# A change to a kernel

A Trainium2 kernel in raw Bass. Each change is traced through the code before it is run; then its result is given, and at the end why.

## The inputs

From the reference program:

~~~python
kernel_name = 'mk_seq_postln_d2_jaxref_r8_7d7fbb'
~~~

The reference program's inputs, by name, type and shape:

~~~text
L0_attn_x: float32 [4, 512, 256]
L0_attn_q_kernel: float32 [256, 256]
L0_attn_k_kernel: float32 [256, 64]
L0_attn_v_kernel: float32 [256, 64]
L0_attn_out_kernel: float32 [256, 256]
L0_ffn_router_w: float32 [8, 256]
L0_ffn_gate_up_proj: float32 [8, 256, 1024]
L0_ffn_down_proj: float32 [8, 512, 256]
L0_ffn_shared_gate_w: float32 [256, 512]
L0_ffn_shared_up_w: float32 [256, 512]
L0_ffn_shared_down_w: float32 [512, 256]
L1_attn_W_qkv: float32 [768, 256]
L1_attn_b_qkv: float32 [768]
L1_attn_W_out: float32 [256, 256]
L1_attn_b_out: float32 [256]
L1_ffn_w_up_q: int32 [1024, 256]
L1_ffn_w_up_scale: float32 [1024, 4]
L1_ffn_b_up: float32 [1024]
L1_ffn_w_up_lora_a: float32 [256, 16]
L1_ffn_w_up_lora_b: float32 [16, 1024]
L1_ffn_w_down_q: int32 [256, 1024]
L1_ffn_w_down_scale: float32 [256, 16]
L1_ffn_b_down: float32 [256]
L1_ffn_w_down_lora_a: float32 [1024, 16]
L1_ffn_w_down_lora_b: float32 [16, 256]
~~~

## The kernel

This version passes the check below. Parts that the changes do not touch are left out, as marked.

~~~python
from contextlib import ExitStack
import numpy as np
import concourse.bass as bass
from concourse import mybir
F32 = mybir.dt.float32
BF16 = mybir.dt.bfloat16
I32 = mybir.dt.int32
U32 = mybir.dt.uint32
ALU = mybir.AluOpType
ACT = mybir.ActivationFunctionType
AX = mybir.AxisListType
P = 128
B = 4
S = 512
C = 256
NC_ = C // P
NT = S // P
TT = B * NT
NH = 16
HD = C // NH
KV0 = 4
QK0 = C + KV0 * HD
QKV0 = C + 2 * KV0 * HD
E = 8
FE = 512
NF = FE // P
MT = TT + E - 1
HID = 1024
NK = HID // P
RANK = 16
BLOCK = 64
HG = NH // 4
STACK = 6 * HD
UNITS = 3
WIDE = 4
OPENING = ("max", 0)
LN_EPS = 1e-5
RMS_EPS = 1e-6
NEG = -1e30
MAXES = [(qt, h, 4 // (qt + 1) if qt < 2 else 1) for half in range(2) for qt in range(NT)
         for h in range(NH // 2 * half, NH // 2 * (half + 1), 4 // (qt + 1) if qt < 2 else 1)]
A_START = """X0 X1 Q0 Q1 Q2 Q3 rp0 rp1 +X0 +X1 V0 T0 rp2 T1 T2 +Q0 +Q1 +Q2 +Q3 +rp0 +rp1 +rp2"""
A_FIRST = """.rw0 | | | | | +T0 .F0 | >X0 | +T1 | +T2 | .F1 | >X1 | | | .F2 | | |"""
A_SECOND = """-F3 .V0 +Q0 | -P0 | -P1 +Q1 | +Q2 | +Q3 | .F0 +rp0 +rp1 +rp2 | -N0 -N1 | -R0 -Sg0 | -Sg1
-Sg2 -Sg3 | +T0 -Su0 .F1 | +T1 +T2 | -Su1 -Su2 | -Su3 | .F2 | -D0 | -D1 |"""
A_THIRD = """-F3 .V0 +X0 +X1 | +Q0 -P0 | -P1 | +Q1 | +Q2 | .F0 +Q3 +rp0 +rp1 +rp2 | -N0 -N1 | | -Sg0
-Sg1 -R0 -Sg2 -Sg3 | -Su0 .F1 | +T0 | +T1 +T2 -Su1 | -Su2 | -Su3 .F2 | -D0 | -D1 |"""
A_LAST = """.V0 -F3 | | -P0 | -P1 | | .F0 | -N0 | -N1 | -R0 | .F1 | | | | .F2 | | |"""
A_END = """-F3 =Sg0 =Sg1 -P0 -P1 =Sg2 =Sg3 =Su0 -N0 -N1 =Su1 -R0 =Su2 RK0 =Su3 rs0 =D0 -Sg0 =D1 ID0 re0 -Sg1 -Su0 -Su1"""
C_START = """Wb0 Wat0 Wat1 Wat2 *Sg2 *Sg3 *Su2 *Su3 Wq0 Wq1 Wq2 Wo0 cL0 cL1 cE0 *D0 *D1 cX0 cX1 +cL0 +cL1 cQ0 cQ1 cK0 cQ2
cK1 cQ3 cK2 cV0 cK3 cV1 +cE0 Wu0 Wu1 Wu2 Wu3 +cX0 +cX1 +cQ0 +cK0 m m m m +cQ1 +cK1 m m m m m m +cQ2 +cK2 m m m m m m
+cQ3 +cK3 m m m m m m m m m m m m m m m m m m Wd0 m m Wd1 m m Wd2 m m Wd3 m m m m cm0 +cV0 cM0 +cV1"""
C_FIRST = """Wul0 Wdl0 +m +m | Wul1 Wdl1 +m +m +m | Wul2 Wdl2 +m +m +m | Wul3 Wdl3 +m +m +m | .cF0 +m +m | +m +m +m +m | +m +m +m +m
| +m +m +m +m | .cF1 +m +m | +m +m +m +m | +m +m +m +m | +m +m +m +m +m | .cF2 +m +m +m +m | +cm0 +cM0 | >cL0 | >cL1 >cE0 |"""
C_SECOND = """-cF3 +cX0 | -cP0 +cX1 +cQ0 | +cK0 -cP1 +cQ1 | +cK1 +cQ2 | .cF0 +cQ3 +cK2 =cO0 +cK3 | +cV0 +cV1 =cO1
| -cN0 -cN1 -cH0 -cH1 >cL0 | -cH2 -cH3 >cL1 >cE0 +m +m +m +m -cH4 +m +m | .cF1 -cH5 +m +m -cH6 +m +m +m
-cH7 +m | +m +m +m | +m +m +m -cD0 +m +m +m | +m +m -cD1 +m +m +m +m | .cF2 +m +m +m -cD2 +m +m | +m
+m +m +m +m +m +m +m +m +m +m +m | +cm0 +cM0 -cD3 |  |"""
C_THIRD = """-cF3 +cX0 | -cP0 +cX1 +cQ0 | +cK0 -cP1 +cQ1 | +cK1 +cQ2 | .cF0 +cQ3 +cK2 =cO0 +cK3 | +cV0 +cV1 =cO1
| -cN0 -cN1 -cH0 -cH1 | -cH2 -cH3 +m +m +m +m -cH4 +m +m | .cF1 -cH5 +m +m +m -cH6 +m +m +m +m | +m
-cH7 | +m +m +m +m -cD0 +m +m +m | +m +m -cD1 +m +m +m | .cF2 +m +m -cD2 +m +m +m | +m +m +m +m +m
+m +m +m +m +m +m +m +m | +cm0 +cM0 -cD3 |  |"""
C_LAST = """-cF3 | -cP0 | -cP1 | =cO0 | .cF0 =cO1 -cN0 -cN1 | -cH0 -cH1 | -cH2 | -cH3 | .cF1 -cH4 | -cH5 |  |
-cH6 | .cF2 -cH7 | -cD0 | -cD1 | -cO0 |"""
C_END = """-cF3 =cD2 -cP0 -cP1 =cD3 -cN0 -cI0 -cI1 -cI2 -cI3 -cI4 -cN1 -cI5 -cI6 -cI7 =cO1 -cI8 -cI9
-cI10 -cI11 -cD0 -cI12 -cI13 -cD1 -cI14 -cI15 -cO0 -cD2 -cD3 -cO1"""
DVE_ONLY = ("rp", "rs", "re", "V", "F", "cF", "cK", "cL", "cE", "cm", "cO")
# ... lines 68 to 98 left out
def a_order():
    return (expand(A_START, 0, [0]) + attention_order([A_FIRST, A_SECOND, A_THIRD, A_LAST], "att")
            + expand(A_END, B, [0]))
def c_order():
    return (expand(C_START, 0, [0]) + attention_order([C_FIRST, C_SECOND, C_THIRD, C_LAST], "catt")
            + expand(C_END, B, [0]))
def post_ln_layers(nc, ins, out):
    a_steps, c_steps = a_order(), c_order()
    shared = [s for s in a_steps + c_steps if "att" not in s[0] and s[0] not in DVE_ONLY and s[:2] != OPENING]
    unit_no = {s: n for n, s in enumerate(shared)}
    with ExitStack() as ctx:
        words = (nc.sbuf_bytes_remaining() if callable(nc.sbuf_bytes_remaining) else nc.sbuf_bytes_remaining) // 32 * 8 - 8
        arena = ctx.enter_context(nc.sbuf_tensor("arena", [P, words], F32))
        ps = ctx.enter_context(nc.psum_tensor("ps", [P, 8, 512], F32))
        top = [0]
        def place(shape, dt=F32):
            n = int(np.prod(shape)) * (2 if dt == BF16 else 4)
            n = (n + 31) // 32 * 8
            at = top[0]
            top[0] += n
            assert top[0] <= words, (top[0] * 4, words * 4)
            ap = arena[:, at:at + n]
            if dt != F32:
                ap = ap.bitcast(dt)
            ap = ap[:, 0:int(np.prod(shape))]
            if len(shape) > 1:
                names = "abcd"[:len(shape)]
                ap = ap.rearrange(f"p ({' '.join(names)}) -> p {' '.join(names)}",
                                  **{x: s for x, s in zip(names[1:], shape[1:])})
            return ap
# ... lines 129 to 146 left out
        top[0] = dn_at
        q_stack = place([2, NH, S], BF16)
        assert top[0] <= after_dn
        top[0] = after_dn
# ... lines 151 to 193 left out
        top[0] = zone
# ... lines 195 to 223 left out
        top[0] = zone_end
        w1_qkv = place([NC_, 3 * C])
        w1_o = place([NC_, C])
        w_up = place([NC_, HID])
        w_dn = place([NK, C])
# ... lines 229 to 249 left out
        top[0] = gu_at
# ... lines 251 to 255 left out
        top[0] = dn_at
# ... lines 257 to 259 left out
        top[0] = zone
        bv_b = place([C])
        bo_b = place([C])
        bd_b = place([C])
        yrow = place([NT, C])
        c_x_t = place([NC_, S])
        c_a_t = place([NC_, S])
        c_x3_t = place([NC_, S])
        y2 = place([NT, C])
        mneg = place([NT, NH])
        mparts = place([NT, 2, NH], BF16)
        m_t = place([S], BF16)
        cattn = place([S])
        cresid = place([S])
        cresid_first = c_x3_t[:, 0, :]
        assert top[0] <= zone_end, (top[0], zone_end)
        top[0] = raw_at
        cparts = place([2, 3, S], BF16)
        qf = [place([S])]
        cprobs = place([2, 4, S])
        co_sb = place([HG, S])
        assert top[0] <= raw_end
        top[0] = raw_end
        qf += [place([S])]
        assert top[0] <= small_at, (top[0], small_at)
        top[0] = end_a
        qscr = nc.dram_tensor("q_stacks_dram", [B, 2, 6, P, S], BF16).ap()
        kscr = nc.dram_tensor("k_stack_dram", [B, 6, KV0 * HD, S], BF16).ap()
        cscr = nc.dram_tensor("stacks_dram", [B, 2, 2, 6, P, S], BF16).ap()
        xs_dram = nc.dram_tensor("xs_dram", [TT * P, C], F32).ap()
        yg_dram = nc.dram_tensor("yg_dram", [MT * P, C], F32).ap()
        def sem(name):
            return ctx.enter_context(nc.semaphore(name))
# ... lines 293 to 342 left out
        s_bias = sem("layer1_bias_loaded")
        deq = sem("dequantised")
        bqk_ready = sem("qk_bias_ready")
        gathered = [sem(f"rows_gathered{i}") for i in range(2)]
        x2_ready = sem("x2_ready")
        cparts_ready = sem("cparts_ready")
        cs_scr = [sem(f"cparts_in_dram{i}") for i in range(2)]
        cs_stack = [[sem(f"cstacks_loaded{h}{i}") for i in range(2)] for h in range(2)]
        m_parts = sem("max_parts_ready")
        s_m = sem("max_rows_loaded")
        pool_parts = sem("pool_parts_chain")
        kones = sem("k_ones_ready")
        x3_ready = sem("x3_ready")
# ... lines 356 to 363 left out
        def yrow_of(b):
            return c_a_t.rearrange("p c (h n) -> p (c h) n", n=C) if b == 1 else yrow
        def h_of(b, f):
            if b < B - 1:
                return h_t[:, f, :]
            return h_last[:, f, :] if f < NF // 2 else hid_t[:, f - NF // 2, :]
        def qk_columns(i):
            return slice(C, QK0) if i == 0 else slice(P * (i - 1), P * i)
        def qk_width(i):
            return KV0 * HD if i == 0 else P
        def bank(step):
            return ps[:, 8 - UNITS + unit_no[step] % UNITS, :]
        def take(pe, step):
            if step[:2] == OPENING:
                if step[2] >= WIDE:
                    pe.wait_ge(max_free[step[2] % WIDE], step[2] // WIDE)
                return ps[:, step[2] % WIDE, :]
            u = unit_no[step]
            if u >= UNITS:
                pe.wait_ge(unit_free[u % UNITS], u // UNITS)
            return ps[:, 8 - UNITS + u % UNITS, :]
        def filled(eng, step):
            if step[:2] == OPENING:
                eng.wait_ge(max_full[step[2] % WIDE], step[2] // WIDE + 1)
                return ps[:, step[2] % WIDE, :]
            u = unit_no[step]
            eng.wait_ge(unit_full[u % UNITS], u // UNITS + 1)
            return ps[:, 8 - UNITS + u % UNITS, :]
        def consumed(eng, step):
            if step[:2] == OPENING:
                eng.wait_ge(max_free[step[2] % WIDE], step[2] // WIDE + 1)
                return
            u = unit_no[step]
            eng.wait_ge(unit_free[u % UNITS], u // UNITS + 1)
        def full_of(step):
            if step[:2] == OPENING:
                return max_full[step[2] % WIDE]
            return unit_full[unit_no[step] % UNITS]
        def free_of(step):
            if step[:2] == OPENING:
                return max_free[step[2] % WIDE]
            return unit_free[unit_no[step] % UNITS]
        block = ctx.enter_context(nc.Block())
        head0, headc = NT * HG, NT * HG
        @block.sync
        def _(sp):
            x_rows = ins["x"].rearrange("b (t p) c -> b p t c", p=P)
            sp.dma_start(ident, ins["ident"]).then_inc(s_ident, 16)
            sp.dma_start(x_sb[:, 0:NT, :], x_rows[0]).then_inc(s_x[0], 16)
# ... lines 413 to 426 left out
            def layer0_parts(b, i):
                w = qk_width(i)
                for j in range(3):
                    if i == 0:
                        dst, src = kscr[b], parts[0:w, 0, 0:3 - j, :]
                    else:
                        dst, src = qscr[b, i - 1], parts[0:w, i % 2, j:j + 1, :].to_broadcast([w, 3 - j, S])
                    sp.dma_start(dst[(0, 3, 5)[j]:(3, 5, 6)[j]].rearrange("r p n -> p r n"), src).then_inc(s_scr[i % 2], 16)
# ... lines 435 to 452 left out
            def gate_up_load(experts):
                for e in experts:
                    sp.dma_start(gu[:, e, :, :], ins["gate_up_proj"][e].rearrange("(c p) n -> p c n", p=P))\
                      .then_inc(s_gu, 16)
            def xs_store(b):
                sp.wait_ge(xs_ready, b + 1)
                sp.dma_start(xs_dram[S * b:S * (b + 1), :].rearrange("(t p) c -> p t c", p=P), xs).then_inc(s_xs, 16)
# ... lines 460 to 492 left out
            def y_store(j, half):
                sp.wait_ge(y_sb, j + 1)
                sp.dma_start(yg_dram[bass.ds(j * P, P), :], yg[:, half, :]).then_inc(y_st[half], 16)
# ... lines 496 to 502 left out
            for dst, src in ((bv_b, ins["b_qkv"][2 * C:3 * C]), (bo_b, ins["b_out"]), (bd_b, ins["b_down"])):
                sp.dma_start(dst, src.rearrange("(a n) -> a n", a=1).to_broadcast([P, C])).then_inc(s_bias, 16)
            sp.dma_start(k_one_rows, ins["bf16_ones"]).then_inc(kones, 16)
            for step in c_steps:
                n, b, i = step
                if n == "cK":
                    half, of_k = i // 2, i % 2
                    sp.wait_ge(cparts_ready, 4 * b + i + 1)
                    for j in range(3):
                        if of_k:
                            dst = cscr[b, 1, half, (0, 3, 5)[j]:(3, 5, 6)[j]]
                            src = cparts[:, 1, 0:3 - j, :]
                        else:
                            dst = cscr[b, 0, half, (0, 3, 5)[j]:(3, 5, 6)[j]]
                            src = cparts[:, 0, j:j + 1, :].to_broadcast([P, 3 - j, S])
                        sp.dma_start(dst.rearrange("r p n -> p r n"), src).then_inc(cs_scr[of_k], 16)
                    if of_k:
                        if b >= 2 and half == 0:
                            sp.wait_ge(pv_done, head0 * B + headc * (b - 1))
                        for t, dst in ((0, cq_stack), (1, ck_stack)):
                            sp.wait_ge(cs_scr[t], 48 * (2 * b + half + 1))
                            sp.dma_start(dst[0:STACK, b % 2, NH // 2 * half:NH // 2 * (half + 1), :],
                                         cscr[b, t, half].rearrange("r (d h) n -> (r d) h n", d=HD))\
                              .then_inc(cs_stack[half][b % 2], 16)
                elif n == "cM":
                    consumed(sp, step)
                    for j in range(2):
# ... lines 530 to 537 left out
        def _(pe):
            def transposes(step, pieces):
                dst = take(pe, step)
                for col, src, idn, rows in pieces:
                    n = src.shape[0]
                    last = nc.tensor.transpose(dst[0:rows, col:col + n], src, idn)
                last.then_inc(full_of(step), 1)
            def products(step, groups):
                dst = take(pe, step)
                for (rows, lo, hi), pairs in groups:
                    for n, (a, w) in enumerate(pairs):
                        last = nc.tensor.matmul(dst[0:rows, lo:hi], a, w, start=(n == 0), stop=(n == len(pairs) - 1))
                last.then_inc(full_of(step), 1)
            def cols(t):
                return slice(P * t, P * (t + 1))
            def shared_expert(step):
                n, b, i = step
                if n == "D":
                    for f in range(NF):
                        consumed(pe, ("Su", b, f))
                    products(step, [((P, C * t, C * (t + 1)), [(h_of(b, f)[:, cols(2 * i + t)], s_down[:, f, :])
                                                              for f in range(NF)]) for t in range(2)])
                else:
                    pe.wait_ge(s_w1, 48)
                    w = s_gate if n == "Sg" else s_up
                    products(step, [((P, 0, S), [(w[:, c, cols(i)], x1_of[b][:, c, :]) for c in range(2)])])
            def xg_turn(j, half, n, i):
                pe.wait_ge(xg_in[half], 16 * (i + 1))
                if n:
                    pe.wait_ge(xgt_sb, j)
                for c in range(2):
                    last = nc.tensor.transpose(ps[:, 4, cols(c)], xg[:, half, cols(c)], ident)
                last.then_inc(xgt_ps, 1)
# ... lines 571 to 646 left out
            def gate_or_up(j, half, n, up, e):
                if not up:
                    pe.wait_ge(xgt_sb, j + 1)
                    if n >= 2:
                        pe.wait_ge(h_done, j - 1)
                for c in range(2):
                    last = nc.tensor.matmul(ps[:, 2 * half + up, :], xg_t[:, half, c, :],
                                            gu[:, e, c, FE * up:FE * (up + 1)], start=(c == 0), stop=(c == 1))
                last.then_inc(u_full if up else g_full, 1)
            def h_turn(j, half, n):
                pe.wait_ge(h_done, j + 1)
                if n:
                    pe.wait_ge(ht_sb, j)
                for f in range(NF):
                    last = nc.tensor.transpose(ps[:, 5, cols(f)], hh[:, half, cols(f)], ident)
                last.then_inc(ht_ps, 1)
            def down(j, half, n, e):
                pe.wait_ge(ht_sb, j + 1)
                if n >= 2:
                    pe.wait_ge(y_sb, j - 1)
                for f in range(NF):
                    last = nc.tensor.matmul(ps[:, 6 + half, 0:C], hh_t[:, half, f, :], dn[:, e, f, :],
                                            start=(f == 0), stop=(f == NF - 1))
                last.then_inc(y_full, 1)
            def expert(j):
                return pe.value_load(ej_i[0:1, bass.ds(j, 1)], min_val=0, max_val=E - 1)
# ... lines 673 to 679 left out
            def tile_body(j, half, n, i, last=0):
                if last < 2:
                    e1 = expert(j + 1)
                    gate_or_up(j + 1, 1 - half, n + 1, 0, e1)
                h_turn(j, half, n)
                if last < 1:
                    xg_turn(j + 2, half, n + 2, i)
                if last < 2:
                    gate_or_up(j + 1, 1 - half, n + 1, 1, e1)
                down(j, half, n, expert(j))
# ... lines 690 to 699 left out
            for step in c_steps:
# ... lines 701 to 792 left out
                elif n == "cP":
                    pe.wait_ge(cat_ready, 2 * (b + 1))
                    products(step, [((P, C * t, C * (t + 1)),
                                     [(c_a_t[:, c, cols(2 * i + t)], w1_o[:, c, :]) for c in range(2)])
                                    for t in range(2)])
                elif n == "cH":
                    consumed(pe, ("cN", b, 0))
                    consumed(pe, ("cN", b, 1))
                    products(step, [((P, 0, S), [(w_up[:, c, cols(i)], c_x3_t[:, c, :]) for c in range(2)])])
                elif n == "cI":
                    half, k = i // NK, i % NK
                    consumed(pe, ("cN", b, half))
                    tok = slice(C * half, C * half + C)
# ... lines 806 to 811 left out
        def _(act):
            copy = ACT.Copy
            for step in a_steps:
                n, b, i = step
                if n == "Q":
# ... lines 817 to 821 left out
                    nc.scalar.activation(rot[:, i, C:QK0], src[:, C:QK0], ACT.Square, accum_out=ss[:, 1, i:i + 1])
                    nc.scalar.activation(qkv[:, i, :], src[:, 0:QKV0], copy).then_inc(free_of(step), 1)
                elif n == "T":
                    if 3 * b + i >= 2:
                        act.wait_ge(s_scr[i % 2], 96 * b if i == 0 else 48 * b if i == 1 else 96 * b + 48)
                    src = filled(act, step)
                    w = qk_width(i)
                    nc.scalar.activation(parts[0:w, i % 2, 0, :], src[0:w, :], copy).then_inc(part1, 1)
                elif n == "attS":
                    if head0 * b + i >= 2:
# ... lines 832 to 837 left out
                elif n == "attP" and i % NT == NT - 1:
                    act.wait_ge(pv_done, head0 * b + i + 1)
                    if b and i == NT - 1:
                        act.wait_ge(at_ready, 2 * b)
                    nc.scalar.activation(o_sb[:, i // NT, :], ps[:, 4, :], copy).then_inc(o_evac, 1)
                elif n in ("X", "N"):
                    dst = {"X": x_t, "N": x1_of[b]}[n]
                    src = filled(act, step).rearrange("p (t c n) -> p t c n", t=2, c=2)
                    nc.scalar.activation(dst[:, :, 2 * P * i:2 * P * (i + 1)].rearrange("p c (t n) -> p t c n", t=2),
                                         src, copy).then_inc(free_of(step), 1)
                elif n == "R":
                    act.wait_ge(topped, 2 * b + 1)
                    nc.scalar.activation(score_e, top8[:, :, 0], ACT.Exp, scale=-1.0).then_inc(exp_sc, 1)
                elif n == "Sg":
                    src = filled(act, step)
                    if 0 < b < B - 1 and i == 0:
                        filled(act, ("D", b - 1, 0))
                        filled(act, ("D", b - 1, 1))
                    nc.scalar.activation(h_of(b, i), src, ACT.Silu).then_inc(free_of(step), 1)
            def silu_tile(j, half, n):
                act.wait_ge(g_full, j + 1)
                if n >= 2:
                    act.wait_ge(h_done, j - 1)
                nc.scalar.activation(sg[:, half, :], ps[:, 2 * half, :], ACT.Silu).then_inc(sg_ready, 1)
            def ht_tile(j, half, n):
                act.wait_ge(ht_ps, j + 1)
                if n >= 2:
                    act.wait_ge(y_full, j - 1)
                nc.scalar.activation(hh_t[:, half, :, :].rearrange("p f n -> p (f n)"), ps[:, 5, :], copy)\
                  .then_inc(ht_sb, 1)
# ... lines 868 to 878 left out
            for step in c_steps:
                n, b, i = step
                if n == "Sg":
                    nc.scalar.activation(h_of(b, i), filled(act, step), ACT.Silu).then_inc(free_of(step), 1)
                elif n in ("Wq", "Wo"):
                    dst = w1_qkv[:, :, 2 * P * i:2 * P * (i + 1)] if n == "Wq" else w1_o
                    src = filled(act, step).rearrange("p (r c n) -> p r c n", r=2, c=2)
                    nc.scalar.activation(dst.rearrange("p c (r n) -> p r c n", r=2), src, copy).then_inc(free_of(step), 1)
                elif n == "Wu":
                    c, half = i // 2, i % 2
                    nc.scalar.activation(w_up[:, c, 512 * half:512 * half + 512], filled(act, step), copy)\
                      .then_inc(free_of(step), 1)
                elif n == "Wd":
                    nc.scalar.activation(w_dn[:, 2 * i:2 * i + 2, :].rearrange("p r n -> p (r n)"), filled(act, step), copy)\
                      .then_inc(free_of(step), 1)
                elif n == "cL" and b == 0 and i == 0:
                    act.wait_ge(y_full, MT)
                    for r in range(2):
                        last = nc.scalar.activation(cv_aug[:, r, :, :, HD:2 * HD].rearrange("p t h d -> p (t h) d"),
                                                    ones[:, 0:NT * NH].unsqueeze(2).to_broadcast([P, NT * NH, HD]), copy)
                    last.then_inc(v_ones, 1)
                elif n in ("cX", "cN"):
                    dst = {"cX": c_x_t, "cN": c_x3_t}[n]
                    src = filled(act, step).rearrange("p (t c n) -> p t c n", t=2, c=2)
                    nc.scalar.activation(dst[:, :, 2 * P * i:2 * P * (i + 1)].rearrange("p c (t n) -> p t c n", t=2),
                                         src, copy).then_inc(free_of(step), 1)
                elif n == "cQ":
                    src = filled(act, step)
                    if 4 * b + i >= 2:
                        act.wait_ge(cparts_ready, 4 * b + i - 1)
                    consumed(act, ("Wb", 0, 0))
                    act.wait_ge(bqk_ready, 1)
                    if 4 * b + i >= 2:
                        act.wait_ge(cs_scr[i % 2], 48 * ((4 * b + i) // 2))
                    for dst in (qf[i % 2], cparts[:, i % 2, 0, :]):
                        w = 2 * (i % 2) + i // 2
                        last = nc.scalar.activation(dst, src, ACT.Identity, bias=b_qk[:, w:w + 1],
                                                    scale=1.0 if i % 2 else 0.25)
                    last.then_inc(free_of(step), 1)
                elif n == "cattS":
                    kt = i % NT
# ... lines 920 to 925 left out
                elif n == "cM":
                    src = filled(act, step).bitcast(BF16)
                    if b:
                        act.wait_ge(s_m, 32 * b)
                    nc.scalar.activation(m_t[0:2 * NH, :], src[0:2 * NH, 0:S], copy).then_inc(free_of(step), 1)
                elif n == "cI":
                    half, k = i // NK, i % NK
                    nc.scalar.activation(hid_t[:, k, C * half:C * half + C], filled(act, step)[:, 0:C], ACT.Relu,
                                         bias=b_up[:, k:k + 1]).then_inc(free_of(step), 1)
                elif n == "cH":
                    nc.scalar.activation(hid_t[:, i, :], filled(act, step), ACT.Relu, bias=b_up[:, i:i + 1])\
                      .then_inc(free_of(step), 1)
        @block.vector
        def _(v):
            done = [0]
            def link(ins_):
                done[0] += 1
                ins_.then_inc(dve, 1)
                v.wait_ge(dve, done[0])
            def tick(ins_):
                done[0] += 1
                ins_.then_inc(dve, 1)
            def settle():
                v.wait_ge(dve, done[0])
            def rsqrt(x, y, t):
                link(nc.vector.tensor_scalar(y.bitcast(I32), x.bitcast(I32), -0.5, float(0x5F3759DF), ALU.mult, ALU.add))
                for _ in range(3):
                    link(nc.vector.tensor_tensor(t, y, y, ALU.mult))
                    link(nc.vector.scalar_tensor_tensor(out=t, in0=t, scalar=-0.5, in1=x, op0=ALU.mult, op1=ALU.mult))
                    link(nc.vector.scalar_tensor_tensor(out=y, in0=t, scalar=1.5, in1=y, op0=ALU.add, op1=ALU.mult))
            def stats(i, rows):
                for t in range(2):
                    tick(nc.vector.bn_stats(st[:, 2 * i + t, :], rows[:, t, :]))
# ... lines 959 to 985 left out
            def norm_step(b, i, dst, rows, done_sem, halves):
                stats(i, rows[:, 2 * i:2 * i + 2, :])
                if halves:
                    normalise(dst[:, 2 * i:2 * i + 2, :], rows[:, 2 * i:2 * i + 2, :], 2 * i, 2 * i + 2, done_sem, 2 * b + i + 1)
                elif i:
                    normalise(dst, rows, 0, NT, done_sem, 2 * b + 2)
            def rows_of(hg, turned, rows_t, norm, r, ready, n):
                by_q = turned.rearrange("p (k r) -> p k r", r=2 * HD)
                link(nc.vector.reciprocal(r, by_q[:, :, HD]))
                half = norm.rearrange("p (k r) -> p k r", r=2 * HD)[:, :, HD * (hg % 2):HD * (hg % 2 + 1)]
                link(nc.vector.tensor_tensor(half, by_q[:, :, 0:HD], r.unsqueeze(2).to_broadcast([P, S // (2 * HD), HD]),
                                             ALU.mult))
                if hg % 2:
                    nc.vector.transpose(rows_t[:, hg // 2, :], norm).then_inc(ready, 1)
                    v.wait_ge(ready, n + hg // 2 + 1)
            def shared_expert(step):
                n, b, i = step
                src = filled(v, step)
                if n == "Su":
                    consumed(v, ("Sg", b, i))
                    nc.vector.tensor_tensor(h_of(b, i), src, h_of(b, i), ALU.mult).then_inc(free_of(step), 1)
                else:
                    rows = x_sb[:, NT * b + 2 * i:NT * b + 2 * i + 2, :]
                    v.wait_ge(xs_ready, b + 1)
                    nc.vector.tensor_tensor(rows, src.rearrange("p (t n) -> p t n", t=2), rows, ALU.add)\
                        .then_inc(free_of(step), 1)
            def xgt_tile(j, half, n):
                v.wait_ge(xgt_ps, j + 1)
                if n >= 2:
                    v.wait_ge(u_full, j - 1)
                nc.vector.tensor_copy(xg_t[:, half, :, :].rearrange("p c n -> p (c n)"), ps[:, 4, 0:C]).then_inc(xgt_sb, 1)
# ... lines 1017 to 1023 left out
            for step in a_steps:
                n, b, i = step
                if n == "rw":
                    nc.vector.tensor_copy(rw_t, filled(v, step)[:, 0:2 * E].rearrange("p (c e) -> p c e", c=2))\
                      .then_inc(free_of(step), 1)
                elif n == "rp":
                    if i == 0:
# ... lines 1031 to 1076 left out
                elif n == "P":
                    tiles = x_sb[:, NT * b:NT * b + NT, :]
                    rows = tiles[:, 2 * i:2 * i + 2, :]
                    src = filled(v, step).rearrange("p (t n) -> p t n", t=2)
                    nc.vector.tensor_tensor(rows, src, rows, ALU.add).then_inc(free_of(step), 1)
                    consumed(v, step)
                    norm_step(b, i, tiles, tiles, x1_ready, False)
                elif n == "R":
                    src = filled(v, step)[:, 0:NT * E].rearrange("p (t e) -> p t e", e=E)
                    nc.vector.tensor_copy(logits, src).then_inc(free_of(step), 1)
                    consumed(v, step)
                    for t in range(NT):
# ... lines 1089 to 1098 left out
                    nc.vector.tensor_tensor(onehot[:, NT * b:NT * b + NT, :], iotae.unsqueeze(1).to_broadcast([P, NT, E]),
                                            idxf.to_broadcast([P, NT, E]), ALU.is_equal).then_inc(topped, 1)
                    v.wait_ge(exp_sc, b + 1)
                    link(nc.vector.tensor_scalar(score, score_e, 1.0, None, ALU.add))
# ... lines 1103 to 1115 left out
                elif n == "RK":
                    src = filled(v, step)
                    flat = "p t e -> p (t e)"
                    tick(nc.vector.tensor_copy(rank.rearrange(flat), src[:, 0:P]))
                    nc.vector.tensor_copy(cnt_a.rearrange(flat), src[:, P:2 * P]).then_inc(free_of(step), 1)
                    consumed(v, step)
                    settle()
# ... lines 1123 to 1170 left out
                elif n == "ID":
                    src = filled(v, step)
                    link(nc.vector.tensor_scalar(id_hi, src[:, 0:MT], float(P), None, ALU.mult))
                    nc.vector.tensor_tensor(ids, src[:, 24:24 + MT], id_hi, ALU.add).then_inc(free_of(step), 1)
            def h_tile(j, half, n):
                v.wait_ge(sg_ready, j + 1)
                v.wait_ge(u_full, j + 1)
                if n >= 2:
                    v.wait_ge(ht_ps, j - 1)
                nc.vector.tensor_tensor(hh[:, half, :], ps[:, 2 * half + 1, :], sg[:, half, :], ALU.mult).then_inc(h_done, 1)
            def y_tile(j, half, n, i):
                v.wait_ge(y_full, j + 1)
                if n >= 2:
                    v.wait_ge(y_st[half], 16 * i)
                nc.vector.tensor_copy(yg[:, half, :], ps[:, 6 + half, 0:C]).then_inc(y_sb, 1)
# ... lines 1186 to 1204 left out
            for step in c_steps:
# ... lines 1206 to 1208 left out
                elif n == "Wat":
                    dst = ua_t if i == 0 else da_t[:, 512 * (i - 1):512 * i]
                    w = C if i == 0 else 512
                    nc.vector.tensor_copy(dst[0:RANK, :], filled(v, step)[0:RANK, 0:w]).then_inc(free_of(step), 1)
                elif n == "Wb":
                    src = filled(v, step)
                    tick(nc.vector.tensor_copy(b_up, src[:, 4:4 + NK]))
                    nc.vector.tensor_copy(b_qk, src[:, 0:4]).then_inc(free_of(step), 1)
                    consumed(v, step)
                    nc.vector.tensor_scalar(b_qk[:, 0:2], b_qk[:, 0:2], 0.25, None, ALU.mult).then_inc(bqk_ready, 1)
                elif n == "Wul":
                    c, half = i // 2, i % 2
                    consumed(v, ("Wu", 0, i))
                    dst = w_up[:, c, 512 * half:512 * half + 512]
                    nc.vector.tensor_tensor(dst, filled(v, step), dst, ALU.add).then_inc(free_of(step), 1)
                elif n == "Wdl":
                    consumed(v, ("Wd", 0, i))
                    dst = w_dn[:, 2 * i:2 * i + 2, :].rearrange("p r n -> p (r n)")
                    nc.vector.tensor_tensor(dst, filled(v, step), dst, ALU.add).then_inc(free_of(step), 1)
                elif n == "cL":
                    tiles = x_sb[:, NT * b:NT * b + NT, :]
                    rows = tiles[:, 2 * i:2 * i + 2, :]
                    if b == B - 1:
                        consumed(v, ("D", b, i))
                    v.wait_ge(gathered[b % 2], 16 * NT * (b // 2 + 1))
# ... lines 1234 to 1238 left out
                elif n == "cK" and b != 1:
                    s = i % 2
                    consumed(v, ("cQ", b, i))
                    if i or b:
                        v.wait_ge(cparts_ready, 4 * b + i)
                    rest = cresid if b else cresid_first
                    link(nc.vector.tensor_tensor(rest, qf[s], cparts[:, s, 0, :], ALU.subtract))
                    link(nc.vector.tensor_copy(cparts[:, s, 1, :], rest))
                    nc.vector.tensor_tensor(cparts[:, s, 2, :], rest, cparts[:, s, 1, :], ALU.subtract)\
                      .then_inc(cparts_ready, 1)
                elif n == "cV":
                    if b == 0 and i == 0:
                        v.wait_ge(s_bias, 48)
                    if b >= 2:
                        v.wait_ge(pv_done, head0 * B + headc * (b - 1))
                    src = filled(v, step).rearrange("p (t h d) -> p t h d", t=2, d=HD)
                    for t in range(2):
                        last = nc.vector.tensor_tensor(cv_aug[:, b % 2, 2 * i + t, :, 0:HD], src[:, t, :, :],
                                                       bv_b.rearrange("p (h d) -> p h d", d=HD), ALU.add)
                        if t == 0:
                            tick(last)
                    last.then_inc(free_of(step), 1)
                    if b == 0:
                        continue
# ... lines 1263 to 1265 left out
                elif n == "max":
# ... lines 1267 to 1270 left out
                    nc.vector.tensor_reduce(mneg[:, qt, h0:h0 + nh],
                                            filled(v, step)[:, 0:nh * w].rearrange("p (h n) -> p h n", n=w),
                                            AX.X, ALU.max, negate=True).then_inc(free_of(step), 1)
                elif n == "cm":
                    for i in range(len(MAXES) - (UNITS if b else WIDE), len(MAXES)):
                        consumed(v, ("max", b, i))
                    link(nc.vector.tensor_copy(mparts[:, :, 0, :], mneg))
                    nc.vector.tensor_tensor(mparts[:, :, 1, :], mneg, mparts[:, :, 0, :], ALU.subtract).then_inc(m_parts, 1)
                elif n == "cF":
                    v.wait_ge(pv_done, head0 * B + headc * b + NT * (i + 1))
# ... lines 1281 to 1283 left out
                elif n == "cP":
# ... lines 1285 to 1288 left out
                    src = filled(v, step).rearrange("p (t n) -> p t n", t=2)
                    nc.vector.tensor_tensor(rows, src, rows, ALU.add).then_inc(free_of(step), 1)
                    consumed(v, step)
                    norm_step(b, i, tiles, tiles, x3_ready, b == B - 1)
# ... lines 1293 to 1297 left out
                elif n == "cD":
                    row = x_sb[:, NT * b + i, :]
                    nc.vector.tensor_tensor(row, filled(v, step)[:, 0:C], row, ALU.add).then_inc(free_of(step), 1)
                    consumed(v, step)
                elif n == "cO":
# ... lines 1303 to 1306 left out
        def _(pool):
            pool.wait_ge(score_ready, 1)
            pool.wait_ge(s_xs, 16 * (B - 1))
            nc.gpsimd.tensor_tensor(xs, x_sb[:, NT * (B - 1):NT * B, :], score.unsqueeze(2).to_broadcast([P, NT, C]),
                                    ALU.mult).then_inc(xs_ready, 1)
            consumed(pool, ("ID", 0, 0))
            pool.wait_ge(s_xs, 16 * B)
            for j in range(MT):
                if j == 2:
                    consumed(pool, ("D", B - 2, 0))
                    consumed(pool, ("D", B - 2, 1))
                    nc.gpsimd.memset(low_rank, 0.0).then_inc(zeroed, 1)
                if j >= 2:
                    pool.wait_ge(xgt_ps, j - 1)
                nc.gpsimd.indirect_dma_start(out=xg[:, j % 2, :], out_offset=None, in_=xs_dram,
                                             in_offset=bass.IndirectOffsetOnAxis(ap=ids[:, j:j + 1], axis=0))\
                  .then_inc(xg_in[j % 2], 16)
            pool.wait_ge(s_nat, 16 * 10)
            nc.gpsimd.tensor_scalar(n_up, n_up.bitcast(I32), 7.5, None, ALU.subtract).then_inc(poolc, 1)
            pool.wait_ge(poolc, 1)
            up4 = n_up.rearrange("p r (k j) -> p (r k) j", j=BLOCK)
            nc.gpsimd.tensor_tensor(up4, up4, n_ups.rearrange("p r k -> p (r k)").unsqueeze(2)
                                    .to_broadcast([P, NK * C // BLOCK, BLOCK]), ALU.mult).then_inc(deq, 1)
            pool.wait_ge(deq, 1)
            nc.gpsimd.tensor_scalar(n_dn, n_dn.bitcast(I32), 7.5, None, ALU.subtract).then_inc(poolc, 1)
            pool.wait_ge(poolc, 2)
            dn4 = n_dn.rearrange("p r (k j) -> p (r k) j", j=BLOCK)
            nc.gpsimd.tensor_tensor(dn4, dn4, n_dns.rearrange("p r k -> p (r k)").unsqueeze(2)
                                    .to_broadcast([P, 2 * HID // BLOCK, BLOCK]), ALU.mult).then_inc(deq, 1)
            pool.wait_ge(deq, 2)
            pool.wait_ge(y_st[0], 16 * (MT // 2 + 1))
            pool.wait_ge(y_st[1], 16 * (MT // 2))
            pool.wait_ge(y_full, MT)
            def gather(b):
                for t in range(NT):
                    nc.gpsimd.indirect_dma_start(out=yrow_of(b)[:, t, :], out_offset=None, in_=yg_dram,
                                                 in_offset=bass.IndirectOffsetOnAxis(ap=slot_i[:, NT * b + t:NT * b + t + 1],
                                                                                     axis=0)).then_inc(gathered[b % 2], 16)
            gather(0)
            gather(1)
            for step in c_steps:
                n, b, i = step
                if n == "cL" and i == 1 and 1 <= b < B - 1:
                    pool.wait_ge(x2_ready, 2 if b == 1 else 2 * b + 2)
                    gather(b + 1)
                if n == "cV" and b == 0:
                    consumed(pool, ("cX", 0, i))
                    pool.wait_ge(s_bias, 48)
                    rows = x_sb[:, 2 * i:2 * i + 2, :]
                    nc.gpsimd.tensor_tensor(rows, rows, bo_b.unsqueeze(1).to_broadcast([P, 2, C]), ALU.add).then_inc(o_bias, 1)
                if n == "cK" and b == 1:
                    t = i % 2
                    consumed(pool, ("cQ", b, i))
                    pool.wait_ge(cparts_ready, 4 * b + i)
                    nc.gpsimd.tensor_tensor(cresid, qf[t], cparts[:, t, 0, :], ALU.subtract).then_inc(pool_parts, 1)
                    pool.wait_ge(pool_parts, 2 * i + 1)
                    nc.gpsimd.tensor_copy(cparts[:, t, 1, :], cresid).then_inc(pool_parts, 1)
                    pool.wait_ge(pool_parts, 2 * i + 2)
                    nc.gpsimd.tensor_tensor(cparts[:, t, 2, :], cresid, cparts[:, t, 1, :], ALU.subtract)\
                      .then_inc(cparts_ready, 1)
                elif n == "cattS":
                    k = head0 * B + headc * b + i
                    kt = i % NT
                    pool.wait_ge(exp_done[0], k + 1)
                    pool.wait_ge(exp_done[1], k + 1)
                    diag = cprobs[:, i % 2, :, P * kt:P * (kt + 1)]
                    nc.gpsimd.affine_select(out=diag, in_=diag, compare_op=ALU.is_ge, fill=0.0, base=0,
                                            pattern=[[0, 4], [1, P]], channel_multiplier=-1).then_inc(masked, 1)
_NAMES = {
# ... lines 1376 to 1384 left out
def shape_constants():
# ... lines 1386 to 1392 left out
    def tiled(a):
        return np.ascontiguousarray(a.reshape(NT, P, HD).transpose(1, 0, 2))
    i = np.arange(P)
    return {
        "bf16_ones": np.full((2, NH * S), 0x3F803F80, np.uint32).view(f),
        "ident": np.eye(P, dtype=f), "upper": (i[:, None] < i[None, :]).astype(f), "cos": tiled(cos), "sin": tiled(sin),
        "iotap": np.tile(np.arange(P, dtype=f), (P, 1)), "iotae": np.tile(np.arange(E, dtype=f), (P, 1)), "tok_id": np.ascontiguousarray(np.arange(TT * P, dtype=f).reshape(TT, P).T), "iotaj": np.tile(np.arange(24, dtype=f), (P, 1)),
    }
def build(nc, arrays):
    args = {n: nc.dram_tensor(f"in_{n}", a.shape, mybir.dt.from_np(a.dtype), kind="ExternalInput").ap()
            for n, a in arrays.items()}
    out = nc.dram_tensor("out_0", (B, S, C), F32, kind="ExternalOutput").ap()
    post_ln_layers(nc, args, out)
# ... lines 1406 to 1427 left out
~~~

## The check

Each version is built for the chip and then run in the instruction-level simulator with its race detector on. The run must end, and the outputs must be finite and agree with the reference within bounds. A version can fail by a data race, a semaphore race, a deadlock, NaN or inf, wrong values, a read of memory that it has not written, or a refusal by the build. The simulator fills memory that was never written with NaN and refuses most reads of bytes that still belong to an earlier tile.

## Change 1, to the kernel above

~~~diff
--- before.py
+++ after.py
@@ -47,11 +47,12 @@
 -Sg1 -R0 -Sg2 -Sg3 | -Su0 .F1 | +T0 | +T1 +T2 -Su1 | -Su2 | -Su3 .F2 | -D0 | -D1 |"""
 A_LAST = """.V0 -F3 | | -P0 | -P1 | | .F0 | -N0 | -N1 | -R0 | .F1 | | | | .F2 | | |"""
 A_END = """-F3 =Sg0 =Sg1 -P0 -P1 =Sg2 =Sg3 =Su0 -N0 -N1 =Su1 -R0 =Su2 RK0 =Su3 rs0 =D0 -Sg0 =D1 ID0 re0 -Sg1 -Su0 -Su1"""
-C_START = """Wb0 Wat0 Wat1 Wat2 *Sg2 *Sg3 *Su2 *Su3 Wq0 Wq1 Wq2 Wo0 cL0 cL1 cE0 *D0 *D1 cX0 cX1 +cL0 +cL1 cQ0 cQ1 cK0 cQ2
-cK1 cQ3 cK2 cV0 cK3 cV1 +cE0 Wu0 Wu1 Wu2 Wu3 +cX0 +cX1 +cQ0 +cK0 m m m m +cQ1 +cK1 m m m m m m +cQ2 +cK2 m m m m m m
-+cQ3 +cK3 m m m m m m m m m m m m m m m m m m Wd0 m m Wd1 m m Wd2 m m Wd3 m m m m cm0 +cV0 cM0 +cV1"""
-C_FIRST = """Wul0 Wdl0 +m +m | Wul1 Wdl1 +m +m +m | Wul2 Wdl2 +m +m +m | Wul3 Wdl3 +m +m +m | .cF0 +m +m | +m +m +m +m | +m +m +m +m
-| +m +m +m +m | .cF1 +m +m | +m +m +m +m | +m +m +m +m | +m +m +m +m +m | .cF2 +m +m +m +m | +cm0 +cM0 | >cL0 | >cL1 >cE0 |"""
+C_START = """Wb0 Wat0 Wat1 Wat2 *Sg2 *Sg3 *Su2 *Su3 Wq0 Wq1 Wq2 Wo0 cL0 cL1 cE0 *D0 *D1 cX0 cX1 Wu0 Wu1 +cL0 +cL1 cQ0 cQ1
+cK0 cQ2 cK1 cQ3 cK2 cV0 cK3 cV1 +cE0 Wu2 Wu3 Wul0 Wul1 Wd0 Wd1 Wul2 Wul3 Wd2 Wd3 +cX0 +cX1 m m m m +cQ0 +cK0
+m m m m m m +cQ1 +cK1 m m m m m m +cQ2 +cK2 m m m m m m m +cQ3 +cK3 m m m Wdl0 m m m m Wdl1 m m m m m m m m m m m m m m
+cm0 Wdl2 Wdl3 cM0 +cV0 +cV1"""
+C_FIRST = """+m +m +m | +m +m +m +m | +m +m +m +m | +m +m +m +m | .cF0 +m +m +m | +m +m +m +m | +m +m +m +m
+| +m +m +m +m | .cF1 +m +m +m | +m +m +m +m | +m +m +m +m | +m +m +m | .cF2 +cm0 | +cM0 >cL0 | >cL1 >cE0 | |"""
 C_SECOND = """-cF3 +cX0 | -cP0 +cX1 +cQ0 | +cK0 -cP1 +cQ1 | +cK1 +cQ2 | .cF0 +cQ3 +cK2 =cO0 +cK3 | +cV0 +cV1 =cO1
 | -cN0 -cN1 -cH0 -cH1 >cL0 | -cH2 -cH3 >cL1 >cE0 +m +m +m +m -cH4 +m +m | .cF1 -cH5 +m +m -cH6 +m +m +m
 -cH7 +m | +m +m +m | +m +m +m -cD0 +m +m +m | +m +m -cD1 +m +m +m +m | .cF2 +m +m +m -cD2 +m +m | +m
@@ -264,8 +265,10 @@
         yrow = place([NT, C])
         c_x_t = place([NC_, S])
         c_a_t = place([NC_, S])
+        c_x3_at = top[0]
         c_x3_t = place([NC_, S])
         y2 = place([NT, C])
+        cparts_first = arena[:, c_x3_at + S:top[0]].bitcast(BF16).rearrange("p (a j n) -> p a j n", a=2, j=3)
         mneg = place([NT, NH])
         mparts = place([NT, 2, NH], BF16)
         m_t = place([S], BF16)
@@ -283,6 +286,9 @@
         qf += [place([S])]
         assert top[0] <= small_at, (top[0], small_at)
         top[0] = end_a
+        low_sum = [cattn, place([S])]
+        def cparts_of(b, i):
+            return cparts_first[:, i % 2] if b == 0 and i >= 2 else cparts[:, i % 2]
         qscr = nc.dram_tensor("q_stacks_dram", [B, 2, 6, P, S], BF16).ap()
         kscr = nc.dram_tensor("k_stack_dram", [B, 6, KV0 * HD, S], BF16).ap()
         cscr = nc.dram_tensor("stacks_dram", [B, 2, 2, 6, P, S], BF16).ap()
@@ -346,7 +352,8 @@
         gathered = [sem(f"rows_gathered{i}") for i in range(2)]
         x2_ready = sem("x2_ready")
         cparts_ready = sem("cparts_ready")
-        cs_scr = [sem(f"cparts_in_dram{i}") for i in range(2)]
+        cs_scr = [[sem(f"cparts_in_dram{i}{h}") for h in range(2)] for i in range(2)]
+        low_added = sem("low_rank_product_added")
         cs_stack = [[sem(f"cstacks_loaded{h}{i}") for i in range(2)] for h in range(2)]
         m_parts = sem("max_parts_ready")
         s_m = sem("max_rows_loaded")
@@ -403,6 +410,7 @@
             if step[:2] == OPENING:
                 return max_free[step[2] % WIDE]
             return unit_free[unit_no[step] % UNITS]
+        low_steps = [s for s in c_steps if s[0] in ("Wul", "Wdl")]
         block = ctx.enter_context(nc.Block())
         head0, headc = NT * HG, NT * HG
         @block.sync
@@ -511,16 +519,16 @@
                     for j in range(3):
                         if of_k:
                             dst = cscr[b, 1, half, (0, 3, 5)[j]:(3, 5, 6)[j]]
-                            src = cparts[:, 1, 0:3 - j, :]
+                            src = cparts_of(b, i)[:, 0:3 - j, :]
                         else:
                             dst = cscr[b, 0, half, (0, 3, 5)[j]:(3, 5, 6)[j]]
-                            src = cparts[:, 0, j:j + 1, :].to_broadcast([P, 3 - j, S])
-                        sp.dma_start(dst.rearrange("r p n -> p r n"), src).then_inc(cs_scr[of_k], 16)
+                            src = cparts_of(b, i)[:, j:j + 1, :].to_broadcast([P, 3 - j, S])
+                        sp.dma_start(dst.rearrange("r p n -> p r n"), src).then_inc(cs_scr[of_k][half], 16)
                     if of_k:
                         if b >= 2 and half == 0:
                             sp.wait_ge(pv_done, head0 * B + headc * (b - 1))
                         for t, dst in ((0, cq_stack), (1, ck_stack)):
-                            sp.wait_ge(cs_scr[t], 48 * (2 * b + half + 1))
+                            sp.wait_ge(cs_scr[t][half], 48 * (b + 1))
                             sp.dma_start(dst[0:STACK, b % 2, NH // 2 * half:NH // 2 * (half + 1), :],
                                          cscr[b, t, half].rearrange("r (d h) n -> (r d) h n", d=HD))\
                               .then_inc(cs_stack[half][b % 2], 16)
@@ -796,6 +804,8 @@
                                      [(c_a_t[:, c, cols(2 * i + t)], w1_o[:, c, :]) for c in range(2)])
                                     for t in range(2)])
                 elif n == "cH":
+                    if b == 0 and i == 0:
+                        pe.wait_ge(low_added, len(low_steps))
                     consumed(pe, ("cN", b, 0))
                     consumed(pe, ("cN", b, 1))
                     products(step, [((P, 0, S), [(w_up[:, c, cols(i)], c_x3_t[:, c, :]) for c in range(2)])])
@@ -888,6 +898,12 @@
                     c, half = i // 2, i % 2
                     nc.scalar.activation(w_up[:, c, 512 * half:512 * half + 512], filled(act, step), copy)\
                       .then_inc(free_of(step), 1)
+                elif n in ("Wul", "Wdl"):
+                    k = low_steps.index(step)
+                    if k >= 2:
+                        act.wait_ge(low_added, k - 1)
+                    src = filled(act, step)
+                    nc.scalar.activation(low_sum[k % 2], src, copy).then_inc(free_of(step), 1)
                 elif n == "Wd":
                     nc.scalar.activation(w_dn[:, 2 * i:2 * i + 2, :].rearrange("p r n -> p (r n)"), filled(act, step), copy)\
                       .then_inc(free_of(step), 1)
@@ -908,9 +924,11 @@
                         act.wait_ge(cparts_ready, 4 * b + i - 1)
                     consumed(act, ("Wb", 0, 0))
                     act.wait_ge(bqk_ready, 1)
-                    if 4 * b + i >= 2:
-                        act.wait_ge(cs_scr[i % 2], 48 * ((4 * b + i) // 2))
-                    for dst in (qf[i % 2], cparts[:, i % 2, 0, :]):
+                    if b and i >= 2:
+                        act.wait_ge(cs_scr[i % 2][0], 48 * (b + 1))
+                    elif b:
+                        act.wait_ge(cs_scr[i % 2][0 if b == 1 else 1], 48 * b)
+                    for dst in (qf[i % 2], cparts_of(b, i)[:, 0, :]):
                         w = 2 * (i % 2) + i // 2
                         last = nc.scalar.activation(dst, src, ACT.Identity, bias=b_qk[:, w:w + 1],
                                                     scale=1.0 if i % 2 else 0.25)
@@ -1216,15 +1234,6 @@
                     nc.vector.tensor_copy(b_qk, src[:, 0:4]).then_inc(free_of(step), 1)
                     consumed(v, step)
                     nc.vector.tensor_scalar(b_qk[:, 0:2], b_qk[:, 0:2], 0.25, None, ALU.mult).then_inc(bqk_ready, 1)
-                elif n == "Wul":
-                    c, half = i // 2, i % 2
-                    consumed(v, ("Wu", 0, i))
-                    dst = w_up[:, c, 512 * half:512 * half + 512]
-                    nc.vector.tensor_tensor(dst, filled(v, step), dst, ALU.add).then_inc(free_of(step), 1)
-                elif n == "Wdl":
-                    consumed(v, ("Wd", 0, i))
-                    dst = w_dn[:, 2 * i:2 * i + 2, :].rearrange("p r n -> p (r n)")
-                    nc.vector.tensor_tensor(dst, filled(v, step), dst, ALU.add).then_inc(free_of(step), 1)
                 elif n == "cL":
                     tiles = x_sb[:, NT * b:NT * b + NT, :]
                     rows = tiles[:, 2 * i:2 * i + 2, :]
@@ -1242,9 +1251,10 @@
                     if i or b:
                         v.wait_ge(cparts_ready, 4 * b + i)
                     rest = cresid if b else cresid_first
-                    link(nc.vector.tensor_tensor(rest, qf[s], cparts[:, s, 0, :], ALU.subtract))
-                    link(nc.vector.tensor_copy(cparts[:, s, 1, :], rest))
-                    nc.vector.tensor_tensor(cparts[:, s, 2, :], rest, cparts[:, s, 1, :], ALU.subtract)\
+                    pt = cparts_of(b, i)
+                    link(nc.vector.tensor_tensor(rest, qf[s], pt[:, 0, :], ALU.subtract))
+                    link(nc.vector.tensor_copy(pt[:, 1, :], rest))
+                    nc.vector.tensor_tensor(pt[:, 2, :], rest, pt[:, 1, :], ALU.subtract)\
                       .then_inc(cparts_ready, 1)
                 elif n == "cV":
                     if b == 0 and i == 0:
@@ -1349,6 +1359,13 @@
                 if n == "cL" and i == 1 and 1 <= b < B - 1:
                     pool.wait_ge(x2_ready, 2 if b == 1 else 2 * b + 2)
                     gather(b + 1)
+                if n in ("Wul", "Wdl"):
+                    k = low_steps.index(step)
+                    consumed(pool, (n[:2], 0, i))
+                    consumed(pool, step)
+                    dst = (w_up[:, i // 2, 512 * (i % 2):512 * (i % 2 + 1)] if n == "Wul" else
+                           w_dn[:, 2 * i:2 * i + 2, :].rearrange("p r n -> p (r n)"))
+                    nc.gpsimd.tensor_tensor(dst, low_sum[k % 2], dst, ALU.add).then_inc(low_added, 1)
                 if n == "cV" and b == 0:
                     consumed(pool, ("cX", 0, i))
                     pool.wait_ge(s_bias, 48)
~~~

### Trace

1. Diff by hunk.
- C_START and C_FIRST: Wu, Wul, Wd, Wdl, cm0, cM0, +cV0/1 and the `m` steps are reordered. This renumbers `unit_no`.
- `cparts_first`: an alias over the second half of c_x3_t plus y2.
- `low_sum`: cattn plus a new `place([S])` at end_a. `cparts_of` picks the parts buffer.
- `cs_scr` becomes 2x2; `low_added` is new; `low_steps` is a list.
- SP: cK stores and stack waits use the new semaphores.
- PE: cH(0,0) waits on low_added.
- ACT: evacuates Wul/Wdl to low_sum, and has new cQ waits.
- DVE: loses the Wul/Wdl branches; cK uses cparts_of.
- Pool: adds low_sum into w_up/w_dn.

2. Do the step counts still hold? MAXES per half is 2+4+8+8=22, so 44. The new C_START has 4+6+6+7+3+4+14=44 `m`. The new C_FIRST has 3+4+4+4+3+4+4=26 on its first line and 4+3+4+4+3=18 on its second, so 44. The bars still give 17 groups, with .cF0, .cF1, .cF2 in groups 5, 9 and 13 as before. Wul0..3, Wdl0..3, Wu0..3 and Wd0..3 each appear once. The counts close. expand and attention_order are partly left out.

3. Shape of the alias. c_x3_t is 1024 words and y2 is 1024. From c_x3_at+512 to top is 1536 words, or 3072 BF16, and 2*3*512=3072. The rearrange fits. `cresid_first` is c_x3_t[:, 0, :], words 0 to 511, disjoint from it.

4. Are the cs_scr counts unambiguous? Each (of_k, half) receives three DMAs of 16 per b, so 48. SP waits `cs_scr[t][half], 48 * (b + 1)` for both t before any store of the next half. For b=0, half 0: 48. For b=1, half 1: 96. For b=3: 192. No later DMA on the same semaphore is in flight during that wait. The Trainium skill's DMA page warns that a sharing DMA may fill a count early; the SP wait excludes that between batches, and each wait takes the full 48.

5. Can ACT overwrite parts still being stored?
- b=0: i=0,1 write cparts and i=2,3 write cparts_first. All four are first uses, so no store wait is needed.
- b=1, i=0: waits cs_scr[0][0]>=48, the store of (0,0), last user of cparts slot 0. b=1, i=2: waits cs_scr[0][0]>=96, the store of (1,0).
- b=2, i=0: waits cs_scr[0][1]>=96, the store of (1,2). b=3, i=3: waits cs_scr[1][0]>=192, the store of (3,1).
All name the previous user. qf is covered by `cparts_ready, 4 * b + i - 1`: at (0,2) the value 1 means that part 0 was finished.

6. Are DVE, Pool and SP on the same buffer? DVE at b=0 uses `pt = cparts_of(b, i)`. Pool at b=1 uses cparts[:, t], which is what cparts_of(1, i) returns. SP uses cparts_of in both branches. Within DVE, the `link` calls order each dependent pair.

7. Is cparts_first free again before c_x3_t is rewritten? ACT writes c_x3_t at cN(0, ·) in C_SECOND, after +cQ0 and +cQ1 of b=2. Those waited cs_scr[0][1] and cs_scr[1][1]>=96, which includes the stores of (0,2) and (0,3). Closed for c_x3_t. The writers of y2 are in omitted lines; the name and the cO order suggest output staging, which comes later.

8. Is cparts_first free at first use? The zone held layer 0 data, and its placements are left out. In the old order c_x3_t[:, 1] and y2 were perhaps first written after Wu and Wd; ACT and DVE now write them from cQ2 of b=0 on, before Wu2. If natural weights lie below, PE would read overwritten bytes. `cresid_first` shows that cresid was avoided at b=0, while c_x3_t half 0 was safe before Wu. Half 1 and y2 follow directly, but the printed lines do not settle it. This stays a residual risk.

9. The low-rank relay. ACT k=2 waits low_added>=1 (add 0 done), k=6 waits >=5 (add 4), k=7 waits >=6 (add 5). Slot k%2 was last read by add k-2, so the counts are exact. Pool waits `consumed(pool, step)`, ACT's increment after writing low_sum, and `consumed(pool, (n[:2], 0, i))`, which names Wu or Wd of the same i, so the base weights exist. All three operands are F32 in SBUF, legal for Pool; PSUM is read only by ACT. free_of is incremented once, by ACT in place of DVE.

10. Is cattn shared wrongly? Its last Pool read is add k=6, Wdl2. DVE's cF0 waits pv_done>=head0*B+4, which follows PE's products and Pool's `masked` steps. Pool performs affine_select after the adds, and an affine_select complete on all eight cores means that each core finished its share of the earlier adds. Whether cattn is free at Wul0, before Wd0, depends on the omitted layout. Every Wu is already evacuated there, and cresid beside it was already used before Wd in the old order. No printed line shows an overlap.

11. Does the relay deadlock? ACT at Wul2 needs Pool's Wul0. Before it Pool needs x2_ready>=2 at +cL1, then cX(0, i) and s_bias>=48 at cV, all from earlier steps. ACT at Wdl2 needs add 4, after Pool's cK3 of b=1. That needs cQ(1,3), earlier on ACT, and cparts_ready>=7. Every wait of the relay points backward in c_steps, so it makes no cycle.

12. Do the weight readers wait? The DVE branch formerly ordered w_up; now PE waits `low_added, len(low_steps)`=8 at cH(0,0), and every later cH, cD and cI follows in PE order. All eight Pool adds precede the cattS steps, so this cannot stall.

13. Moved m, cm and cM. cm(0) follows all 44 `m`, and the last four cover the four OPENING banks. cm(1) checks maxes 41 to 43, consecutive units covering all three banks. +cX of b=1 overwrites c_x_t only after PE has run cV(0, ·), because its own product comes later on PE. +cV of b=1 reads c_x_t before the next +cX, in C_SECOND.

14. Space: one more 2 KiB placement after end_a. The total cannot be formed from the printed lines; `assert top[0] <= words` would refuse an overflow.

15. Weighing. Counts, semaphores and operand rules close. What remains is layout overlap at y2 and cattn, and space, all unseen. The riskiest new access is ACT's reuse of low_sum, closed by `act.wait_ge(low_added, k - 1)`. The early write of cparts_first is the main residual. The forecast is a pass.

Verdict before the run: it passes the check (chance of passing: 72 in 100).

### Result

The version passed the check. It also gave the right result on a Trainium2 chip.

## Why change 1 passed

A near version deadlocked:

~~~text
DeadlockException: Deadlock detected!
simulate(): machine quiescent with 11 timeline(s) still parked — deadlock:
  The program has branches, so an instruction said to be still to come may never run.
  Core 0: DVE is stuck at I-6904 (EventSemaphore, just before kernel.py:1287): first_maxima_free0 (Sem192) is 10 and must be >= 11. Everything found on this core that adds to it has run; DVE I-6895 (TensorReduce, kernel.py:1281) is the last in program order.
  Core 0: SP is stuck at I-279 (DMACopy, kernel.py:538): unit_free2 (Sem119) is 45 and must be >= 46. ACT I-5241 (Activation, kernel.py:948) would add 1, but ACT is stuck at it; 75 more instructions would add to it.
[cut]
~~~

From that version to this one:

~~~diff
--- before.py
+++ after.py
@@ -50,5 +50,5 @@
 C_START = """Wb0 Wat0 Wat1 Wat2 *Sg2 *Sg3 *Su2 *Su3 Wq0 Wq1 Wq2 Wo0 cL0 cL1 cE0 *D0 *D1 cX0 cX1 Wu0 Wu1 +cL0 +cL1 cQ0 cQ1
 cK0 cQ2 cK1 cQ3 cK2 cV0 cK3 cV1 +cE0 Wu2 Wu3 Wul0 Wul1 Wd0 Wd1 Wul2 Wul3 Wd2 Wd3 +cX0 +cX1 m m m m +cQ0 +cK0
-m m m m m +cQ1 +cK1 m m m m m +cQ2 +cK2 m m m m m m +cQ3 +cK3 m m m Wdl0 m m m m Wdl1 m m m m m m m m m m m m m
+m m m m m m +cQ1 +cK1 m m m m m m +cQ2 +cK2 m m m m m m m +cQ3 +cK3 m m m Wdl0 m m m m Wdl1 m m m m m m m m m m m m m m
 cm0 Wdl2 Wdl3 cM0 +cV0 +cV1"""
 C_FIRST = """+m +m +m | +m +m +m +m | +m +m +m +m | +m +m +m +m | .cF0 +m +m +m | +m +m +m +m | +m +m +m +m
~~~

The rule comes from the code: a step waited for must also be issued. `MAXES` has 2·(2+4+8+8) = 44 entries. The `cm` branch waits for a range ending at `len(MAXES)`, whatever the schedule string contains. For b=0 it calls `consumed(v, ("max", b, i))` for i = 40 to 43, and i=40 asks `max_free[0]` for 40//4+1 = 11.

The rewritten `C_START` holds 4+6+6+7+3+4+14 = 44 `m` before `cm0`. The line beginning `m m m m m m +cQ1 +cK1` carries 40 of them. The near version had 5+5+6+3+4+13 = 36 there, so 40 in all, and steps 40 to 43 were never issued. Bank 0 was then freed by steps 0, 4, …, 36, which is ten times. The message matches: `first_maxima_free0` "is 10 and must be >= 11", with everything found that adds to it already run.

`consumed` computes the OPENING target without `unit_no`, so the missing steps raise no lookup error there. SP's wait on `unit_free2` (45, needs 46) names an ACT instruction at which ACT is stuck; it is likely downstream of DVE, but the cut message does not show the link.

The relay's waits point backward in `c_steps`: `act.wait_ge(low_added, k - 1)` protects each `low_sum` slot, and PE's wait for all eight adds protects the weights.

The trace in hindsight. The forecast was right. Step 2 decided it: 44 entries in `MAXES`, 44 `m` in `C_START`, 44 in `C_FIRST`, and 17 groups. Step 13 named the waits on the last four maxima but did not say that a missing `m` would park DVE there. The result shows no fault from the doubts of steps 7, 8, 10 and 14: y2's other users, the early write of `cparts_first`, the reuse of cattn, and space after `end_a`. Those steps rested on left-out lines, and steps 7 and 8 partly on a guess about y2 and the old order. The margin in bytes stays unknown.

To carry over. When a schedule string is rewritten by hand, count each repeated step against the table whose length fixes the consumers' waits, here the `m` steps against `MAXES` for each batch before its `cm`. Then check that each new buffer relay waits only on steps issued earlier.
